# A change to a kernel

A Trainium2 kernel in Tile for eight cores. Each change is traced through the code before it is run; then its result is given, and at the end why.

## The inputs

From the reference program:

~~~python
kernel_name = 'mk_macaron_d1_jaxref_r4_02c34a'
~~~

The reference program's inputs, by name, type and shape, before any split over the cores:

~~~text
L0_attn_x: bfloat16 [8, 512, 256]
L0_attn_Wq: bfloat16 [256, 256]
L0_attn_Wk: bfloat16 [256, 256]
L0_attn_Wv: bfloat16 [256, 256]
L0_attn_Wb: bfloat16 [256, 4]
L0_attn_qc_w: bfloat16 [256, 4]
L0_attn_kc_w: bfloat16 [256, 4]
L0_attn_vc_w: bfloat16 [256, 4]
L0_attn_fir_s: bfloat16 [4, 64, 3]
L0_attn_fir_l: bfloat16 [4, 64, 31]
L0_attn_gW1: bfloat16 [1280, 128]
L0_attn_gb1: bfloat16 [128]
L0_attn_gW2: bfloat16 [128, 4]
L0_attn_gb2: bfloat16 [4]
L0_attn_temp: bfloat16 [4]
L0_attn_eps_floor: bfloat16 [4, 4]
L0_attn_onorm_w: bfloat16 [64]
L0_attn_Wo: bfloat16 [256, 256]
L0_ffn_w1: bfloat16 [256, 1024]
L0_ffn_b1: bfloat16 [1024]
L0_ffn_w2: bfloat16 [1024, 256]
L0_ffn_b2: bfloat16 [256]
~~~

## The kernel

This version passes the check below. Parts that the changes do not touch are left out, as marked.

~~~python
import concourse.bass as bass
import numpy as np
import concourse.tile as tile
from concourse import mybir
F32 = mybir.dt.float32
BF = mybir.dt.bfloat16
I32 = mybir.dt.int32
ACT = mybir.ActivationFunctionType
ALU = mybir.AluOpType
AX = mybir.AxisListType
MAGIC = float(0x5F3759DF)
def input_shard_spec():
    return {"L0_attn_x": (("core_a", "core_b", "hbm"), None, None)}
class Lazy:
    def __init__(self, al, geo, ops=()):
        self.al, self.geo, self.ops = al, geo, ops
    def _do(self, f):
        return Lazy(self.al, f(self.geo), self.ops + (f,))
    def __getitem__(self, i):
        return self._do(lambda a: a[i])
    def rearrange(self, *a, **kw):
        return self._do(lambda x: x.rearrange(*a, **kw))
    def unsqueeze(self, n):
        return self._do(lambda x: x.unsqueeze(n))
    def to_broadcast(self, s):
        return self._do(lambda x: x.to_broadcast(s))
    @property
    def shape(self):
        return self.geo.shape
    def real(self):
        a = self.al.tile[:]
        for f in self.ops:
            a = f(a)
        return a
class Alloc:
    def __init__(self, name, dtype):
        self.name, self.dtype, self.tile, self.bank, self.left = name, dtype, None, None, 0
        self.pe = None
class Node:
    def __init__(self, eng):
        self.eng, self.fns, self.cost, self.lat = eng, [], 0.0, 0.0
        self.deps, self.succ, self.allocs = set(), set(), {}
        self.at, self.tag, self.alt, self.load, self.lead = 0.0, "", None, [], 0.0
class Engine:
    def __init__(self, r, eng, real):
        self.r, self.eng, self.real = r, eng, real
    def __getattr__(self, name):
        f = getattr(self.real, name)
        return lambda *a, **kw: self.r.op(self.eng, name, f, a, kw)
PECOL = 0.0006
DENSE = 700.0
LEAD = 0.0
KEPT = ("pg", "po")
SAME = {"PE": 0.0, "DVE": 0.09, "ACT": 0.09, "Pool": 0.05, "LD": 0.0, "SP": 0.0, "DMA": 0.0}
HOP = {"PE": 0.2, "DVE": 0.1, "ACT": 0.1, "Pool": 0.12, "SP": 0.0, "LD": 0.0, "DMA": 0.0}
class Recorder:
    def __init__(self, nc, ps, geo, nbanks):
        self.nc, self.ps, self.nbanks = nc, ps, nbanks
        self.geo = {F32: geo[:], BF: geo[:].bitcast(BF)}
        self.tensor, self.vector = Engine(self, "PE", nc.tensor), Engine(self, "DVE", nc.vector)
        self.scalar, self.gpsimd = Engine(self, "ACT", nc.scalar), Engine(self, "Pool", nc.gpsimd)
        self.sync = Engine(self, "SP", nc.sync)
        self.any = self
        self.nodes, self.state, self.group = [], {}, None
        self.key, self.row = None, 0
    def copy(self, out, in_, scale=1.0):
        nc = self.nc
        def f(out, in_):
            if self.now == "DVE":
                if scale == 1.0:
                    return nc.vector.tensor_copy(out=out, in_=in_)
                return nc.vector.tensor_scalar(out=out, in0=in_, scalar1=scale, scalar2=None, op0=ALU.mult)
            return nc.scalar.activation(out=out, in_=in_, func=ACT.Copy, scale=scale)
        self.op("ANY", "copy", f, (), {"out": out, "in_": in_})
    def tt(self, out, in0, in1, op):
        def f(out, in0, in1):
            return (self.nc.vector if self.now == "DVE" else self.nc.gpsimd).tensor_tensor(out=out, in0=in0, in1=in1, op=op)
        self.op("ANY", "tt", f, (), {"out": out, "in0": in0, "in1": in1})
    def bank(self, name, dtype=F32):
        return Lazy(Alloc(name, dtype), self.geo[dtype])
    def grp(self, name):
        self.group = name
    def region(self, ap):
        al = None
        if isinstance(ap, Lazy):
# ... lines 86 to 91 left out
        row = int(np.prod(t.shape[1:]))
        p0, f0 = divmod(ap.offset, row)
        idx = np.array([f0])
        for st, n in ap.ap[1:]:
# ... lines 96 to 99 left out
        return name, (4, row * es), (p0 // 32, (p0 + ap.ap[0][1] - 1) // 32 + 1, idx)
    def touch(self, nid, ap, write):
        name, shp, reg = self.region(ap)
        st = self.state.get(name)
        if st is None:
            st = self.state[name] = (np.full(shp, -1, np.int32), [])
        last, readers = st
        node = self.nodes[nid]
# ... lines 108 to 112 left out
        node.deps.update(int(q) for q in np.unique(last[m]) if q >= 0 and q != nid)
# ... lines 114 to 131 left out
    def isap(v):
        return isinstance(v, Lazy) or (hasattr(v, "tensor") and hasattr(v, "ap"))
    def size(self, ap):
        return int(np.prod(ap.shape[1:])) if len(ap.shape) > 1 else 1
    def op(self, eng, name, f, a, kw):
# ... lines 137 to 148 left out
        node.tag = (out.al.name if isinstance(out, Lazy) else out.name)
# ... lines 150 to 156 left out
        geo = [v.geo if isinstance(v, Lazy) else v for v in every]
# ... lines 158 to 166 left out
        elif eng == "DVE":
            node.cost += 0.07 + n * (0.0083 if name == "reciprocal" else self.rate(name, geo))
        elif eng == "ANY":
            if name == "tt":
                node.alt = {"DVE": 0.07 + n * self.rate(name, geo), "Pool": 0.12 + n * 0.0018}
            else:
                node.alt = {"DVE": 0.07 + n * self.rate(name, geo), "ACT": 0.05 + n * 0.00084}
            node.cost = min(node.alt.values())
        elif eng == "ACT":
            node.cost += 0.05 + n * 0.00084 + (0.09 if self.isap(kw.get("bias")) else 0.0)
        elif eng == "Pool":
            node.cost += 0.12 + n * 0.0018
        else:
            node.cost, node.lat = max(0.38, self.move(out)), 3.4
        real = lambda v: v.real() if isinstance(v, Lazy) else v
        node.fns.append(lambda: f(*[real(v) for v in a], **{q: real(v) for q, v in kw.items()}))
    @staticmethod
    def rate(name, geo):
        slow = name in ("tensor_reduce", "transpose") or any(v.dtype in (F32, I32) or any(st == 0 and n > 1 for st, n in v.ap[1:]) for v in geo)
        return 0.00104 if slow else 0.00053
    @staticmethod
    def move(ap):
        run = ap.shape[-1] * 2
        return ap.shape[0] * int(np.prod(ap.shape[1:])) * 2 / 360e3 * (1 if run >= 512 else 2)
    def load(self, out, tm):
        tm[0] += 0.38
        tm[1] = max(tm[1], tm[0] + 1.4) + self.move(out)
        self.nodes.append(Node("LD"))
        self.key = None
        self.touch(len(self.nodes) - 1, out, True)
        self.nodes[-1].at = tm[1] + 1.95
    def custom(self, eng, cost, fn, reads, after=None):
        self.nodes.append(Node(eng))
        self.key = None
        if after is not None:
            self.nodes[-1].deps.add(after)
        for v in reads:
            self.touch(len(self.nodes) - 1, v, False)
        self.nodes[-1].cost = cost
        self.nodes[-1].fns.append(fn)
        return len(self.nodes) - 1
    def issue(self):
# ... lines 209 to 226 left out
        while ready:
# ... lines 228 to 272 left out
            for al in n.allocs:
                if al.tile is None:
                    al.tile = self.ps.tile([128, 512 if al.dtype == F32 else 1024], al.dtype, tag=f"b{al.bank}", name=al.name, bufs=1)
# ... lines 276 to 299 left out
class K:
    def __init__(self, tc, ins, c, w, rec, pw):
        self.tc, self.nc, self.ins, self.c, self.w, self.rec, self.pw = tc, rec, ins, c, self, rec, pw
        self.wp, self.held = w, {}
    def tile(self, shape, dtype, tag, name, bufs=1):
        n, ts = self.held.setdefault(tag, [0, []])
        if len(ts) < bufs:
            ts.append(self.wp.tile(shape, dtype, tag=f"{tag}_{len(ts)}", name=name, bufs=1))
        self.held[tag][0] += 1
        return ts[n % bufs]
    def bank(self, tag, name, dtype=F32):
        return self.rec.bank(name, dtype)
    def warm(self, n, rhs=None):
        if rhs is None:
            rhs = self.ident[:].unsqueeze(1).to_broadcast([128, 4, 128])
        for _ in range(n):
            self.nc.tensor.matmul(self.pw[:], lhsT=self.ident[:], rhs=rhs, start=True, stop=True)
    def rsqrt(self, hf, xe, n, name, sqrt_out=None, last=None):
        nc, w = self.nc, self.w
        t = w.tile([128, n], I32, tag=f"{name}_t{hf}", name=name + "_t")
        y = w.tile([128, n], F32, tag=f"{name}_y{hf}", name=name + "_y")
        g = w.tile([128, n], F32, tag=f"{name}_g{hf}", name=name + "_g")
        a = w.tile([128, n], F32, tag=f"{name}_a{hf}", name=name + "_a")
        nc.vector.tensor_scalar(out=t[:], in0=xe.bitcast(I32), scalar1=1, scalar2=None, op0=ALU.arith_shift_right)
        nc.vector.tensor_scalar(out=y[:].bitcast(I32), in0=t[:], scalar1=-1.0, scalar2=MAGIC, op0=ALU.mult, op1=ALU.add)
        nc.vector.tensor_tensor(out=g[:], in0=xe, in1=y[:], op=ALU.mult)
        for step in range(2):
            nc.vector.scalar_tensor_tensor(out=a[:], in0=y[:], scalar=-0.5, in1=g[:], op0=ALU.mult, op1=ALU.mult)
            if step == 1 and sqrt_out is not None:
                av, gv = a[:], g[:]
                if len(sqrt_out.shape) == 3:
                    av, gv = (q.rearrange("p (a b) -> p a b", a=sqrt_out.shape[1]) for q in (av, gv))
                nc.vector.scalar_tensor_tensor(out=sqrt_out, in0=av, scalar=1.5, in1=gv, op0=ALU.add, op1=ALU.mult)
                return None
            if step == 1 and last is not None:
                yb = w.tile([128, n], last, tag=f"{name}_b{hf}", name=name + "_b")
                nc.vector.scalar_tensor_tensor(out=yb[:], in0=a[:], scalar=1.5, in1=y[:], op0=ALU.add, op1=ALU.mult)
                return yb
            nc.vector.scalar_tensor_tensor(out=y[:], in0=a[:], scalar=1.5, in1=y[:], op0=ALU.add, op1=ALU.mult)
            if step == 0:
                nc.vector.scalar_tensor_tensor(out=g[:], in0=a[:], scalar=1.5, in1=g[:], op0=ALU.add, op1=ALU.mult)
        return y
    def load(self):
        nc, c, ins = self.nc, self.c, self.ins
        tm = [0.0, 0.0]
        def dma(out, in_):
            nc.nc.sync.dma_start(out=out, in_=in_)
            nc.load(out, tm)
        self.x = c.tile([128, 4, 256], BF, name="x")
        xr = ins["L0_attn_x"][0, :, :].rearrange("(i u s) h -> i s u h", i=4, u=32, s=4)
        self.w1 = c.tile([128, 2, 1024], BF, name="w1")
        w1r = ins["L0_ffn_w1"][:, :].rearrange("(k p) f -> p k f", p=128)
        self.b1 = c.tile([8, 128], BF, name="b1")
        self.small = c.tile([16, 128], BF, name="small")
        nc.nc.gpsimd.memset(self.small[:], 0.0)
        self.crow = c.tile([3, 1024], BF, name="crow")
        self.wall = c.tile([128, 2, 772], BF, name="wall")
        self.w2 = c.tile([128, 8, 256], BF, name="w2")
        self.b2 = c.tile([128, 256], BF, name="b2")
# ... lines 359 to 372 left out
        self.fr = c.tile([128, 2, 34], BF, name="fr")
        dma(out=self.fr[:, :, 0:31], in_=ins["L0_attn_fir_l"][:, :, :].rearrange("(a h) d j -> (h d) a j", a=2))
        dma(out=self.fr[:, :, 31:34], in_=ins["L0_attn_fir_s"][:, :, :].rearrange("(a h) d j -> (h d) a j", a=2))
        self.gw1 = c.tile([128, 10, 128], BF, name="gw1")
        dma(out=self.gw1[:], in_=ins["L0_attn_gW1"][:, :].rearrange("(k p) f -> p k f", p=128))
        self.w1h, self.w1st, self.w1br = self.gw1[:, 0:2], self.gw1[:, 2:8], self.gw1[:, 8:10]
# ... lines 379 to 381 left out
        self.w2g = c.tile([128, 4], BF, name="w2g")
        dma(out=self.w2g[:], in_=ins["L0_attn_gW2"][:, :])
        self.gsm = c.tile([128, 24], BF, name="gsm")
# ... lines 385 to 387 left out
        self.wo = c.tile([128, 2, 256], BF, name="wo")
        dma(out=self.wo[:], in_=ins["L0_attn_Wo"][:, :].rearrange("(k p) f -> p k f", p=128))
    def consts(self):
        nc, c = self.nc, self.c
        self.ident = ident = c.tile([128, 128], BF, name="ident")
        nc.gpsimd.memset(ident[:], 0.0)
        nc.gpsimd.affine_select(out=ident[:], in_=ident[:], compare_op=ALU.not_equal, fill=1.0, base=0,
                                pattern=[[-1, 128]], channel_multiplier=1)
        self.mhalf = c.tile([128, 8], F32, name="mhalf")
        nc.gpsimd.memset(self.mhalf[:], -0.5)
    def prep_b1(self):
        nc, c = self.nc, self.c
        p = self.bank("f", "pb1", BF)
        nc.tensor.transpose(out=p[:, 0:8], in_=self.b1[:], identity=self.ident[0:8, 0:8])
        self.b1c = c.tile([128, 8], F32, name="b1c")
        nc.vector.tensor_copy(out=self.b1c[:], in_=p[:, 0:8])
    def consts2(self):
        nc, c, ident = self.nc, self.c, self.ident
        self.permq = c.tile([128, 128], BF, name="permq")
        self.permn = c.tile([128, 128], BF, name="permn")
        nc.vector.tensor_copy(out=self.permn[:].rearrange("p (u s) -> p s u", s=4), in_=ident[:].rearrange("p (s u) -> p s u", s=4))
        nc.vector.tensor_copy(out=self.permq[:].rearrange("p (s u) -> p s u", s=4), in_=ident[:].rearrange("p (u s) -> p s u", s=4))
        self.i4 = c.tile([128, 32], BF, name="i4")
        i4a = c.tile([128, 64], BF, name="i4a")
        nc.vector.tensor_tensor(out=i4a[:], in0=ident[:, 0:64], in1=ident[:, 64:128], op=ALU.add)
        nc.vector.tensor_tensor(out=self.i4[:], in0=i4a[:, 0:32], in1=i4a[:, 32:64], op=ALU.add)
        self.ipat = c.tile([128, 4, 64], BF, name="ipat")
        nc.vector.tensor_copy(out=self.ipat[:], in_=i4a[:].unsqueeze(1).to_broadcast([128, 4, 64]))
        self.maska = c.tile([128, 2, 32], BF, name="maska")
        nc.gpsimd.memset(self.maska[:], -1.0)
        self.maskt = c.tile([128, 128], BF, name="maskt")
# ... lines 419 to 429 left out
    def prep_small2(self):
        nc, c = self.nc, self.c
        p = self.bank("f", "psmall2", BF)
        nc.tensor.transpose(out=p[:, 0:16], in_=self.small[:], identity=self.ident[0:16, 0:16])
        self.cols2 = c.tile([128, 16], F32, name="cols2")
        nc.vector.tensor_copy(out=self.cols2[:], in_=p[:, 0:16])
    def prep_wf(self):
        nc, c = self.nc, self.c
        sel = c.tile([3, 3, 128], BF, name="sel")
        nc.vector.tensor_scalar(out=sel[:], in0=self.ident[0:3, 0:3].unsqueeze(2).to_broadcast([3, 3, 128]), scalar1=0.5, scalar2=None, op0=ALU.mult)
        wcb = c.tile([128, 4, 768], BF, name="wcb")
        cr = self.crow[:].rearrange("o (c j) -> o c j", j=4)
        pv = None
        self.wf = wf = c.tile([128, 2, 4, 772], BF, name="wf")
# ... lines 444 to 459 left out
    def prep_fir(self):
        nc, c = self.nc, self.c
        rev = c.tile([34, 34], BF, name="rev")
# ... lines 463 to 466 left out
        ft = c.tile([34, 2, 128], BF, name="ft")
# ... lines 468 to 470 left out
        nc.scalar.copy(out=ft[:], in_=p[0:34, 0:256].rearrange("p (a b) -> p a b", a=2))
# ... lines 472 to 474 left out
        fv = c.tile([128, 2, 34], BF, name="fv")
        nc.scalar.copy(out=fv[:], in_=p[:, 0:68].rearrange("p (a b) -> p a b", a=2))
        dg = c.tile([128, 2, 34, 32], BF, name="dg")
# ... lines 478 to 480 left out
        self.tl = c.tile([128, 8, 36, 32], BF, tag="tl", name="tl")
        self.ts = c.tile([128, 8, 8, 32], BF, name="ts")
# ... lines 483 to 485 left out
        dd = nc.nc.dram_tensor("fir_taps", [2, 128, 34 * 32], BF)
# ... lines 487 to 493 left out
        self.v = c.tile([128, 8, 136], BF, name="v")
        nc.gpsimd.memset(self.v[:, :, 0:8], 0.0)
    def prep_gate(self):
        nc, c, ident = self.nc, self.c, self.ident
        oneh = c.tile([128, 2, 128], BF, name="oneh")
# ... lines 499 to 501 left out
        rep = c.tile([128, 4, 4, 32], BF, name="rep")
        repd = c.tile([128, 2, 64], BF, name="repd")
# ... lines 504 to 506 left out
        self.w1b = c.tile([128, 3, 2, 128], BF, name="w1b")
        self.w1d = c.tile([128, 2, 128], BF, name="w1d")
# ... lines 509 to 522 left out
        for par in range(2):
            nc.scalar.copy(out=self.w1d[64 * par:64 * par + 64, par, :], in_=p[64 * par:64 * par + 64, 0:128])
        ind = c.tile([128, 6, 8], BF, name="ind")
# ... lines 526 to 534 left out
        wsum = c.tile([8, 128], BF, name="wsum")
        nc.vector.tensor_copy(out=wsum[:], in_=p[0:8, 0:128])
        eh = c.tile([8, 4, 32], BF, name="eh")
        nc.gpsimd.memset(eh[:], 0.0)
        for c0, n, r0 in ((0, 4, 4), (4, 1, 2), (5, 2, 0), (8, 1, 3)):
            nc.gpsimd.tensor_copy(out=eh[:, :, c0:c0 + n], in_=ident[0:8, r0:r0 + n].unsqueeze(1).to_broadcast([8, 4, n]))
        p2 = self.bank("f", "pst2")
        nc.tensor.matmul(p2[:, 0:128], lhsT=eh[:].rearrange("p a b -> p (a b)"), rhs=wsum[:], start=True, stop=True)
        self.wst = c.tile([128, 128], BF, name="wst")
        nc.scalar.copy(out=self.wst[:], in_=p2[:, 0:128])
        t4 = c.tile([128, 4], F32, name="t4")
        nc.vector.tensor_scalar(out=t4[:], in0=self.gsm[:, 4:8], scalar1=0.2, scalar2=10.0, op0=ALU.max, op1=ALU.min)
        self.invt = c.tile([128, 4], F32, name="invt")
        nc.vector.reciprocal(out=self.invt[:], in_=t4[:])
        b2t = c.tile([1, 4, 4], F32, name="b2t")
        nc.vector.tensor_tensor(out=b2t[:], in0=self.gsm[0:1, 0:4].unsqueeze(1).to_broadcast([1, 4, 4]),
                                in1=self.invt[0:1].unsqueeze(2).to_broadcast([1, 4, 4]), op=ALU.mult)
        self.b2r = c.tile([1, 2, 2, 16], BF, name="b2r")
# ... lines 553 to 556 left out
        self.w2t = c.tile([128, 4, 4], BF, name="w2t")
        nc.vector.tensor_tensor(out=self.w2t[:], in0=self.w2g[:].unsqueeze(1).to_broadcast([128, 4, 4]),
                                in1=self.invt[:].unsqueeze(2).to_broadcast([128, 4, 4]), op=ALU.mult)
        self.one = c.tile([1, 128], BF, name="one")
        nc.vector.memset(self.one[:], 1.0)
        self.floor = c.tile([128, 16], F32, name="floor")
        nc.vector.tensor_scalar(out=self.floor[:], in0=self.gsm[:, 8:24], scalar1=1e-7, scalar2=0.1, op0=ALU.max, op1=ALU.min)
        self.wos = c.tile([128, 2, 256], BF, name="wos")
        nc.vector.tensor_scalar(out=self.wos[:], in0=self.wo[:], scalar1=self.cols2[:, 1:2], scalar2=None, op0=ALU.mult)
        self.sall = c.tile([128, 17, 2, 64], BF, name="sall")
        self.hs = c.tile([128, 3, 128], BF, name="hs")
# ... lines 568 to 571 left out
        self.hd = c.tile([128, 2], BF, name="hd")
        nc.gpsimd.memset(self.hd[:], 0.0)
        for par in range(2):
            nc.gpsimd.memset(self.hd[64 * par:64 * par + 64, par:par + 1], 1.0 / 64)
    def layernorm(self, hf, src, name):
        nc, w = self.nc, self.w
        st = w.tile([128, 2, 6], F32, tag=f"ln_st_{hf}", name=name + "_st")
        mv = w.tile([128, 2, 2], F32, tag=f"ln_mv_{hf}", name=name + "_mv")
        r = w.tile([128, 2], F32, tag=f"ln_r_{hf}", name=name + "_r")
# ... lines 581 to 591 left out
        xn = w.tile([128, 2, 256], BF, tag=f"ln_xn_{hf}", name=name + "_xn")
# ... lines 593 to 596 left out
    def ffn(self, hf, xn, name):
# ... lines 598 to 604 left out
        xt = w.tile([128, 2, 256], BF, tag=f"ffn_xt_{hf}", name=name + "_xt")
        nc.any.copy(out=xt[:], in_=ptv)
        h = w.tile([128, 8, 256], BF, tag=f"ffn_h_{hf}", name=name + "_h")
# ... lines 608 to 617 left out
        pys = []
# ... lines 619 to 625 left out
    def ffn1(self, hf):
        nc, w = self.nc, self.w
        src = self.x[:, 2 * hf:2 * hf + 2, :]
        xb = w.tile([128, 2, 256], F32, tag=f"xb_{hf}", name="xb")
# ... lines 630 to 632 left out
        py = yield from self.ffn(hf, xn, "f1")
        yield
        x1 = w.tile([128, 2, 256], F32, tag=f"x1_{hf}", name="x1")
# ... lines 636 to 638 left out
    def proj(self, hf, x1):
        nc, w, c = self.nc, self.w, self.c
        if hf == 0:
            self.xt2 = c.tile([128, 2, 516], BF, name="xt2")
# ... lines 643 to 651 left out
        nc.any.copy(out=xt2[:, :, 4 + 256 * hf:260 + 256 * hf], in_=ptv)
        y = w.tile([128, 2, 768], BF, tag=f"y_{hf}", name="y")
        xe = w.tile([128, 2, 12], F32, tag=f"xe_{hf}", name="xe")
        ss = w.tile([128, 2, 8], F32, tag=f"ss_{hf}", name="ss")
        be = w.tile([128, 2, 4], F32, tag=f"be_{hf}", name="be")
        for i in range(2):
# ... lines 658 to 669 left out
            th = w.tile([128, 772], F32, tag="th", name="th", bufs=2)
# ... lines 671 to 676 left out
            sq = w.tile([128, 512], BF, tag="sq", name="sq", bufs=1)
# ... lines 678 to 685 left out
        sb = w.tile([128, 2, 4], F32, tag=f"sb_{hf}", name="sb")
        nc.vector.tensor_tensor(out=sb[:], in0=be[:], in1=rv[:, :, 8:12], op=ALU.mult)
        sc = w.tile([128, 2, 4], F32, tag=f"sc_{hf}", name="sc")
        nc.vector.tensor_tensor(out=sc[:], in0=sb[:], in1=rv[:, :, 4:8], op=ALU.mult)
        vk = w.tile([128, 2, 2, 4, 64], BF, tag=f"vk_{hf}", name="vk")
        qn = w.tile([128, 2, 256], BF, tag=f"qn_{hf}", name="qn")
# ... lines 692 to 698 left out
    def delta(self, hf, y, vk, qn):
        nc, w = self.nc, self.w
        qt = w.tile([128, 2, 256], BF, tag=f"qt_{hf}", name="qt")
        kt = w.tile([128, 2, 256], BF, tag=f"kt_{hf}", name="kt")
# ... lines 703 to 710 left out
        nc.any.copy(out=kt[:], in_=pv[:, 0])
        nc.any.copy(out=qt[:], in_=pv[:, 1])
        yield
        X = w.tile([128, 2, 2, 4, 32], BF, tag=f"X0_{hf}", name="X0")
        at = w.tile([128, 2, 4, 128], BF, tag=f"at_{hf}", name="at")
# ... lines 716 to 725 left out
        for par in range(2):
# ... lines 727 to 736 left out
        for par in range(2):
# ... lines 738 to 740 left out
        R = w.tile([128, 8, 2, 32], BF, tag=f"R0_{hf}", name="R0")
# ... lines 742 to 747 left out
        nc.scalar.copy(out=R[:, :, 1], in_=px[:, 0:256].rearrange("p (n c) -> p n c", n=8))
        for lev in range(1, 5):
            last = lev == 4
            xl = w.tile([128, 8, 32], BF, tag=f"xl_{hf}", name=f"xl{lev}", bufs=2)
# ... lines 752 to 758 left out
            Rn = w.tile([128, 8, 2, 32], BF, tag=f"R{lev}_{hf}", name=f"R{lev}")
# ... lines 760 to 762 left out
            R = Rn
        pT = R[:, :, 0]
        yield
        uw = w.tile([128, 2, 4, 128], BF, tag=f"uw_{hf}", name="uw")
# ... lines 767 to 778 left out
        mb = w.tile([128, 8, 256], BF, tag=f"ffn_h_{hf}", name="mb")
        mb = mb[:].rearrange("p a b -> p (a b)").rearrange("p (b n t c) -> p b n t c", b=4, n=4, t=2)
        for b0 in (0, 2):
# ... lines 782 to 819 left out
        q2 = w.tile([128, 2, 256], BF, tag=f"q2_{hf}", name="q2")
        nc.any.copy(out=q2[:], in_=pwv)
# ... lines 822 to 848 left out
        ot = w.tile([128, 2, 256], BF, tag=f"ot_{hf}", name="ot")
        nc.vector.tensor_copy(out=ot[:], in_=pov)
        otsq = w.tile([128, 2, 256], BF, tag=f"otsq_{hf}", name="otsq")
        nc.scalar.activation(out=otsq[:], in_=pov, func=ACT.Square)
        return ot, otsq
    def fir(self, hf, y):
        nc, w, v = self.nc, self.w, self.v
        u0 = 8 + 64 * hf
        tm = w.tile([128, 4, 2, 256], BF, tag=f"tm_{hf}", name="tm")
# ... lines 858 to 860 left out
        nc.any.copy(out=tm[:, 3].rearrange("p i c -> p (i c)"), in_=pv[:])
        for i in range(2):
            nc.vector.transpose(out=v[:, :, u0 + 32 * i:u0 + 32 * i + 32], in_=tm[:, 3, i].rearrange("p (g c) -> p g c", g=8))
        fb = w.tile([128, 2, 8, 64], BF, tag=f"fb_{hf}", name="fb")
        sq = w.tile([128, 3, 8, 64], BF, tag="fsq", name="fsq", bufs=1)
# ... lines 866 to 871 left out
        nc.any.copy(out=fb[:, 1], in_=pl[:].rearrange("p (g u) -> p g u", g=8))
# ... lines 873 to 878 left out
        nc.any.copy(out=fb[:, 0], in_=pf[:].rearrange("p (g u) -> p g u", g=8))
        nc.scalar.activation(out=sq[:, 0], in_=pf[:].rearrange("p (g u) -> p g u", g=8), func=ACT.Square)
        srcs = (fb[:, 0], fb[:, 1], v[:, :, u0:u0 + 64])
        nc.any.tt(out=sq[:, 2], in0=srcs[2], in1=srcs[2], op=ALU.mult)
# ... lines 883 to 887 left out
        for j in (2, 1, 0):
            for gg in range(2):
                nc.tensor.matmul(pss[:, 0:256].rearrange("p (h u) -> p h u", h=4), lhsT=self.hs[:, j, :],
                                 rhs=sq[:, j].rearrange("p (h g) u -> p g h u", g=2)[:, gg], start=n == 0, stop=n == 5)
                n += 1
        ssq = w.tile([128, 8, 32], F32, tag=f"ssq_{hf}", name="ssq")
        nc.vector.transpose(out=ssq[:], in_=pss[:, 0:256].rearrange("p (h u) -> p h u", u=32))
        xe = w.tile([128, 8, 4], F32, tag=f"gxe_{hf}", name="gxe")
        nc.vector.tensor_scalar(out=xe[:], in0=ssq[:, :, 0:4], scalar1=1e-8, scalar2=None, op0=ALU.max)
        stat = w.tile([128, 4, 2, 32], BF, tag=f"stat_{hf}", name="stat")
        nc.gpsimd.memset(stat[:], 0.0)
        self.rsqrt(hf, xe[:].rearrange("p a b -> p (a b)"), 32, "gr", sqrt_out=stat[:, :, :, 5:9].rearrange("p h i r -> p (h i) r"))
        m1 = w.tile([128, 24, 32], BF, tag="m1", name="m1", bufs=1)
        m2 = w.tile([128, 24, 16], BF, tag="m2", name="m2", bufs=1)
        ta, tb = (tm[:, b0:b1].rearrange("p b i (h d) -> p (b i h) d", h=4) for b0, b1 in ((0, 2), (3, 4)))
        nc.vector.tensor_tensor(out=m1[:, 0:16], in0=ta[:, :, 0:32], in1=ta[:, :, 32:64], op=ALU.max)
        nc.vector.tensor_tensor(out=m1[:, 16:24], in0=tb[:, :, 0:32], in1=tb[:, :, 32:64], op=ALU.max)
        nc.vector.tensor_tensor(out=m2[:], in0=m1[:, :, 0:16], in1=m1[:, :, 16:32], op=ALU.max)
        for b, n in ((0, 0), (1, 1), (3, 2)):
            nc.vector.tensor_reduce(out=stat[:, :, :, b].rearrange("p h i -> p i h"), in_=m2[:, 8 * n:8 * n + 8].rearrange("p (i h) d -> p i h d", i=2), axis=AX.X, op=ALU.max)
        return fb, tm, stat
    def gate(self, hf, firs, ot, x1):
        nc, w, v = self.nc, self.w, self.v
        fb, tm, stat = firs
# ... lines 912 to 919 left out
        nc.any.copy(out=tm[:, 2], in_=pdv)
        md = w.tile([128, 2, 4, 32], BF, tag=f"md_{hf}", name="md")
        tv = tm[:, 2].rearrange("p i (h d) -> p i h d", h=4)
        nc.vector.tensor_tensor(out=md[:], in0=tv[:, :, :, 0:32], in1=tv[:, :, :, 32:64], op=ALU.max)
        nc.vector.tensor_reduce(out=stat[:, :, :, 2].rearrange("p h i -> p i h"), in_=md[:], axis=AX.X, op=ALU.max)
        yield
        pss = self.bank(hf, "pss")
# ... lines 927 to 929 left out
        xe = w.tile([128, 8], F32, tag=f"dxe_{hf}", name="dxe")
        yield
        nc.vector.tensor_scalar(out=xe[:], in0=pss[:, 0:8], scalar1=1e-8, scalar2=None, op0=ALU.max)
        self.rsqrt(hf, xe[:], 8, "dr", sqrt_out=stat[:, :, :, 4].rearrange("p h i -> p i h"))
        stt = w.tile([128, 4, 2, 32], BF, tag=f"statT_{hf}", name="statT")
        nc.vector.transpose(out=stt[:], in_=stat[:])
        xv = self.xt2[:, :, 4 + 256 * hf:260 + 256 * hf].rearrange("p k (i u s) -> p k s i u", i=2, s=4)
        hm = w.tile([128, 4, 2, 4, 32], BF, tag="hm", name="hm", bufs=1)
        pg = [self.bank("f" if s < 2 else hf, "pg") for s in range(4)]
        self.rec.grp(f"pgx{hf}")
        for s in range(4):
            for k in range(2):
                nc.tensor.matmul(pg[s][:, 0:256].rearrange("p (h i u) -> p h i u", h=4, i=2), lhsT=self.w1h[:, k, :],
                                 rhs=xv[:, k, s].unsqueeze(1).to_broadcast([128, 4, 2, 32]), start=k == 0, stop=False, skip_group_check=True)
        for gg in range(2):
            for j in (2, 1, 0):
                self.rec.grp(f"pgf{hf}{j}{gg}")
                for s in range(4):
                    sl = slice(32 * s, 32 * s + 32)
                    rhs = v[sl, :, u0:u0 + 64] if j == 2 else fb[sl, j]
                    nc.tensor.matmul(pg[s][:, 0:256].rearrange("p (h u) -> p h u", h=4), lhsT=self.w1b[sl, j, gg, :],
                                     rhs=rhs.rearrange("p (h g) u -> p g h u", g=2)[:, gg], start=False, stop=False, skip_group_check=True)
        self.rec.grp(f"pgd{hf}")
        for s in range(4):
            sl = slice(32 * s, 32 * s + 32)
            for par in range(2):
                nc.tensor.matmul(pg[s][:, 0:256].rearrange("p (c q i u) -> p q c i u", c=2, q=2, i=2)[:, par], lhsT=self.w1d[:, par, :],
                                 rhs=ot[:].rearrange("p c (i t) -> p c i t", i=2)[:, :, :, sl], start=False, stop=False, skip_group_check=True)
        self.rec.grp(f"pgs{hf}")
        for s in range(4):
            sl = slice(32 * s, 32 * s + 32)
            nc.tensor.matmul(pg[s][:, 0:256], lhsT=self.wst[sl, :], rhs=stt[sl].rearrange("p h i u -> p (h i u)"),
                             start=False, stop=True, skip_group_check=True)
        self.rec.grp(None)
        yield
        for s in range(4):
            nc.scalar.activation(out=hm[:, :, :, s, :], in_=pg[s][:, 0:256].rearrange("p (h i u) -> p h i u", h=4, i=2), func=ACT.Gelu, bias=self.cols2[:, 0:1])
        pl = self.bank(hf, "plog")
        for part in range(2):
            nc.tensor.matmul(pl[:, 0:32], lhsT=self.one[:], rhs=self.b2r[0:1, part].rearrange("p a b -> p (a b)"), start=part == 0, stop=False, skip_group_check=True)
        for i in range(2):
            for h in range(4):
                nc.tensor.matmul(pl[:, 16 * i + 4 * h:16 * i + 4 * h + 4], lhsT=hm[:, h, i].rearrange("p s u -> p (s u)"), rhs=self.w2t[:, h, :],
                                 start=False, stop=i == 1 and h == 3, skip_group_check=True)
        yield
        z = w.tile([128, 8, 4], F32, tag=f"z_{hf}", name="z")
        plv = pl[:, 0:32].rearrange("p (n b) -> p n b", b=4)
        mx = w.tile([128, 8], F32, tag=f"zmx_{hf}", name="zmx")
        nc.vector.tensor_reduce(out=mx[:], in_=plv, axis=AX.X, op=ALU.max)
        nc.vector.tensor_tensor(out=z[:], in0=plv, in1=mx[:].unsqueeze(2).to_broadcast([128, 8, 4]), op=ALU.subtract)
        th = w.tile([128, 8, 4], F32, tag=f"zth_{hf}", name="zth")
        nc.scalar.activation(out=th[:], in_=z[:], func=ACT.Tanh, scale=0.5)
        yield
        den = w.tile([128, 8, 4], F32, tag=f"zden_{hf}", name="zden")
        nc.vector.tensor_scalar(out=den[:], in0=th[:], scalar1=-1.0, scalar2=1.0, op0=ALU.mult, op1=ALU.add)
        nc.vector.reciprocal(out=den[:], in_=den[:])
        e = w.tile([128, 8, 4], F32, tag=f"ze_{hf}", name="ze")
        nc.vector.scalar_tensor_tensor(out=e[:], in0=th[:], scalar=1.0, in1=den[:], op0=ALU.add, op1=ALU.mult)
        yield
        sm = w.tile([128, 8], F32, tag=f"zsm_{hf}", name="zsm")
        fl = w.tile([128, 8, 4], F32, tag=f"zfl_{hf}", name="zfl")
        nc.vector.tensor_reduce(out=sm[:], in_=e[:], axis=AX.X, op=ALU.add)
        nc.vector.tensor_tensor(out=fl[:].rearrange("p (i h) b -> p i h b", i=2), in0=self.floor[:].rearrange("p (h b) -> p h b", h=4).unsqueeze(1).to_broadcast([128, 2, 4, 4]),
                                in1=sm[:].rearrange("p (i h) -> p i h", i=2).unsqueeze(3).to_broadcast([128, 2, 4, 4]), op=ALU.mult)
        e2 = w.tile([128, 8, 4], BF, tag=f"ze2_{hf}", name="ze2")
# ... lines 995 to 997 left out
        s2 = w.tile([128, 8], F32, tag=f"zs2_{hf}", name="zs2")
        os_ = w.tile([128, 2, 4], F32, tag=f"oss_{hf}", name="oss")
        o = w.tile([128, 2, 256], BF, tag=f"o_{hf}", name="o")
        for i in range(2):
            yield
            pr = w.tile([128, 4, 256], BF, tag="pr", name="pr", bufs=2)
            for b0, n in ((0, 1), (1, 1), (2, 2)):
                nc.any.tt(out=pr[:, b0:b0 + n].rearrange("p b (h d) -> p b h d", h=4), in0=tm[:, b0:b0 + n, i].rearrange("p b (h d) -> p b h d", h=4),
                          in1=e[:, 4 * i:4 * i + 4, b0:b0 + n].rearrange("p h b -> p b h").unsqueeze(3).to_broadcast([128, n, 4, 64]), op=ALU.mult)
            p2 = w.tile([128, 2, 256], BF, tag=f"pr2_{hf}", name="pr2", bufs=2)
            nc.any.tt(out=p2[:], in0=pr[:, 0:2], in1=pr[:, 2:4], op=ALU.add)
            nc.any.tt(out=o[:, i], in0=p2[:, 0], in1=p2[:, 1], op=ALU.add)
            yield
            sq = w.tile([128, 256], BF, tag=f"osq_{hf}", name="osq")
            nc.scalar.activation(out=sq[:], in_=o[:, i], func=ACT.Square)
            nc.vector.tensor_reduce(out=os_[:, i], in_=sq[:].rearrange("p (h d) -> p h d", h=4), axis=AX.X, op=ALU.add)
        yield
        nc.vector.tensor_reduce(out=s2[:], in_=e[:], axis=AX.X, op=ALU.add)
        nc.vector.scalar_tensor_tensor(out=s2[:], in0=s2[:], scalar=1e-5, in1=s2[:], op0=ALU.mult, op1=ALU.mult)
        oe = w.tile([128, 8], F32, tag=f"oe_{hf}", name="oe")
        nc.vector.scalar_tensor_tensor(out=oe[:], in0=os_[:].rearrange("p a b -> p (a b)"), scalar=1.0 / 64, in1=s2[:], op0=ALU.mult, op1=ALU.add)
        rr = self.rsqrt(hf, oe[:], 8, "or", last=BF)
        yield
        on = w.tile([128, 2, 256], BF, tag=f"on_{hf}", name="on")
        for i in range(2):
            nc.any.tt(out=on[:, i].rearrange("p (h d) -> p h d", h=4), in0=o[:, i].rearrange("p (h d) -> p h d", h=4),
                      in1=rr[:, 4 * i:4 * i + 4].unsqueeze(2).to_broadcast([128, 4, 64]), op=ALU.mult)
        pot = self.bank(hf, "pot", BF)
        potv = pot[:, 0:512].rearrange("p (c t) -> p c t", c=2)
        for i in range(2):
            for ct in range(2):
                nc.tensor.transpose(out=potv[:, ct, 128 * i:128 * i + 128], in_=on[:, i, 128 * ct:128 * ct + 128], identity=self.ident[:])
        yield
        ont = w.tile([128, 2, 256], BF, tag=f"ont_{hf}", name="ont")
        nc.any.copy(out=ont[:], in_=potv)
        yield
        pys = [self.bank(hf, "pwo") for _ in range(2)]
        for i in range(2):
            for ct in range(2):
                nc.tensor.matmul(pys[i][:, 0:256], lhsT=ont[:, ct, 128 * i:128 * i + 128], rhs=self.wos[:, ct, :], start=ct == 0, stop=ct == 1)
        yield
        x2 = w.tile([128, 2, 256], F32, tag=f"x2_{hf}", name="x2")
        for i in range(2):
            nc.vector.tensor_tensor(out=x2[:, i], in0=x1[:, i], in1=pys[i][:, 0:256], op=ALU.add)
        return x2
    def ffn2(self, hf, x2):
        nc, w = self.nc, self.w
        xb = w.tile([128, 2, 256], F32, tag=f"xb_{hf}", name="xb")
        for i in range(2):
            nc.any.tt(out=xb[:, i], in0=x2[:, i], in1=self.b2h[:], op=ALU.add)
        for i in range(2):
            st = w.tile([128, 6], F32, tag=f"ln3_st_{hf}{i}", name="ln3_st")
            mv = w.tile([128, 2], F32, tag=f"ln3_mv_{hf}{i}", name="ln3_mv")
            r = w.tile([128, 1], F32, tag=f"ln3_r_{hf}{i}", name="ln3_r")
            nc.vector.bn_stats(out=st[:], in_=x2[:, i, :])
            nc.vector.bn_aggr(out=mv[:], in_=st[:])
            nc.gpsimd.tensor_scalar(out=r[:], in0=mv[:, 1:2], scalar1=1e-5, scalar2=0.0, op0=ALU.add, op1=ALU.add)
            nc.gpsimd.tensor_tensor(out=r[:], in0=r[:], in1=self.mhalf[:, 0:1], op=ALU.pow)
            xn = w.tile([128, 2, 256], BF, tag=f"ln_xn_{hf}", name="ln3_xn")[:, i]
            nc.vector.tensor_scalar(out=xn, in0=x2[:, i, :], scalar1=mv[:, 0:1], scalar2=r[:], op0=ALU.subtract, op1=ALU.mult)
            pt = self.bank(hf, "f2_pt", BF)
            for kk in range(2):
                nc.tensor.transpose(out=pt[:, 128 * kk:128 * kk + 128], in_=xn[:, 128 * kk:128 * kk + 128], identity=self.ident[:])
            xt = w.tile([128, 2, 256], BF, tag=f"ffn_xt_{hf}", name="f2_xt")[:, i]
            nc.any.copy(out=xt, in_=pt[:, 0:256])
            h = w.tile([128, 8, 256], BF, tag=f"ffn_h_{hf}", name="f2_h")[:, :, 128 * i:128 * i + 128]
            for fp in range(2):
                pm = self.bank(hf, "f2_pm")
                nc.tensor.matmul(pm[:].rearrange("p (f t) -> p f t", f=4), lhsT=self.b1[:], rhs=self.ident[0:8, 4 * fp:4 * fp + 4].unsqueeze(2).to_broadcast([8, 4, 128]),
                                 start=True, stop=False, skip_group_check=True)
                for ff in range(4):
                    f = 4 * fp + ff
                    for kk in range(2):
                        nc.tensor.matmul(pm[:, 128 * ff:128 * ff + 128], lhsT=self.w1[:, kk, 128 * f:128 * f + 128], rhs=xt[:, 128 * kk:128 * kk + 128],
                                         start=False, stop=ff == 3 and kk == 1, skip_group_check=True)
                nc.scalar.activation(out=h[:, 4 * fp:4 * fp + 4, :], in_=pm[:].rearrange("p (f t) -> p f t", f=4), func=ACT.Gelu)
            py = self.bank(hf, "f2_py")
            for f in range(8):
                nc.tensor.matmul(py[:, 0:256], lhsT=h[:, f, :], rhs=self.w2[:, f, :], start=f == 0, stop=f == 7)
            out = w.tile([128, 256], BF, tag=f"outt_{hf}{i}", name="outt")
            nc.vector.scalar_tensor_tensor(out=out[:], in0=py[:, 0:256], scalar=0.5, in1=xb[:, i], op0=ALU.mult, op1=ALU.add)
            self.sent = self.rec.custom("DMA", 3.0, (lambda o, i: lambda: self.emit(self, hf, i, o))(out, i), [out[:]], self.sent)
        if hf == 0:
            self.rec.nodes[self.sent].lead = LEAD
def drain(g):
    while True:
        try:
            next(g)
        except StopIteration as e:
            return e.value
def compute(tc, ins, emit):
    eng = mybir.EngineType
    with tc.tile_pool(name="c", bufs=1) as c, tc.tile_pool(name="w", bufs=1) as w, \
            tc.tile_pool(name="ps", bufs=1, space=bass.MemoryType.PSUM) as ps:
        pw = ps.tile([128, 512], F32, tag="pw", name="pw", bufs=1)
        rec = Recorder(tc.nc, ps, pw, 7)
        k = K(tc, ins, c, w, rec, pw)
        k.emit, k.sent = emit, None
        nc = rec
        k.load()
        k.consts()
        k.warm(14)
        k.prep_b1()
        k.b2h = c.tile([128, 256], F32, name="b2h")
        nc.gpsimd.tensor_scalar(out=k.b2h[:], in0=k.b2[:], scalar1=0.5, scalar2=0.0, op0=ALU.mult, op1=ALU.add)
        k.consts2()
        k.prep_wf()
        k.prep_fir()
        k.prep_small2()
        k.prep_gate()
        for hf in range(2):
            x1 = drain(k.ffn1(hf))
            pr = drain(k.proj(hf, x1))
            firs = drain(k.fir(hf, pr[0]))
            ot = drain(k.delta(hf, *pr))
            x2 = drain(k.gate(hf, firs, ot, x1))
            k.ffn2(hf, x2)
        with tc.manual_schedule(engines={eng.PE, eng.DVE, eng.Activation, eng.Pool}):
            rec.pw = pw
            wide = k.ident[:].unsqueeze(1).to_broadcast([128, 4, 128])
            rec.filler = lambda: tc.nc.tensor.matmul(pw[:], lhsT=k.ident[:], rhs=wide, start=True, stop=True)
            rec.issue()
def kernel(tc, ins, outs):
# ... lines 1121 to 1123 left out
    def emit(k, hf, i, o):
        n = 2 * hf + i
        if n == 0:
            box["every"] = [k.c.tile([128, 4, 8, 256], BF, tag="tl", name="every")]
# ... lines 1128 to 1140 left out
~~~

## The check

Each version is built for the chip and then run in the instruction-level simulator with its race detector on. The run must end, and the outputs must be finite and agree with the reference within bounds. A version can fail by a data race, a semaphore race, a deadlock, NaN or inf, wrong values, a read of memory that it has not written, or a refusal by the build. The simulator fills memory that was never written with NaN and refuses most reads of bytes that still belong to an earlier tile. Tile gives a tile its slot at its first write; tiles of one tag take their slots in the order in which the code first writes them, while other ready work may be reordered; a deadlock over slots is found when the kernel is built.

## Change 1, to the kernel above

~~~diff
--- before.py
+++ after.py
@@ -175,14 +175,14 @@
         elif eng == "ACT":
             node.cost += 0.05 + n * 0.00084 + (0.09 if self.isap(kw.get("bias")) else 0.0)
         elif eng == "Pool":
-            node.cost += 0.12 + n * 0.0018
+            node.cost += 0.12 + n * (0.16 if kw.get("op") == ALU.pow else 0.0018)
         else:
             node.cost, node.lat = max(0.38, self.move(out)), 3.4
         real = lambda v: v.real() if isinstance(v, Lazy) else v
         node.fns.append(lambda: f(*[real(v) for v in a], **{q: real(v) for q, v in kw.items()}))
     @staticmethod
     def rate(name, geo):
-        slow = name in ("tensor_reduce", "transpose") or any(v.dtype in (F32, I32) or any(st == 0 and n > 1 for st, n in v.ap[1:]) for v in geo)
+        slow = name in ("tensor_reduce", "transpose") or any(v.dtype in (F32, I32) or v.ap[-1][0] == 0 for v in geo)
         return 0.00104 if slow else 0.00053
     @staticmethod
     def move(ap):
@@ -395,6 +395,8 @@
                                 pattern=[[-1, 128]], channel_multiplier=1)
         self.mhalf = c.tile([128, 8], F32, name="mhalf")
         nc.gpsimd.memset(self.mhalf[:], -0.5)
+        self.phalf = c.tile([128, 32], F32, name="phalf")
+        nc.gpsimd.memset(self.phalf[:], 0.5)
     def prep_b1(self):
         nc, c = self.nc, self.c
         p = self.bank("f", "pb1", BF)
@@ -538,8 +540,12 @@
         nc.gpsimd.memset(eh[:], 0.0)
         for c0, n, r0 in ((0, 4, 4), (4, 1, 2), (5, 2, 0), (8, 1, 3)):
             nc.gpsimd.tensor_copy(out=eh[:, :, c0:c0 + n], in_=ident[0:8, r0:r0 + n].unsqueeze(1).to_broadcast([8, 4, n]))
+        eb = c.tile([1, 4, 32], BF, name="eb")
+        nc.gpsimd.memset(eb[:], 0.0)
+        nc.gpsimd.memset(eb[:, :, 9:10], 1.0)
         p2 = self.bank("f", "pst2")
-        nc.tensor.matmul(p2[:, 0:128], lhsT=eh[:].rearrange("p a b -> p (a b)"), rhs=wsum[:], start=True, stop=True)
+        nc.tensor.matmul(p2[:, 0:128], lhsT=eh[:].rearrange("p a b -> p (a b)"), rhs=wsum[:], start=True, stop=False)
+        nc.tensor.matmul(p2[:, 0:128], lhsT=eb[:].rearrange("p a b -> p (a b)"), rhs=self.small[0:1, :], start=False, stop=True)
         self.wst = c.tile([128, 128], BF, name="wst")
         nc.scalar.copy(out=self.wst[:], in_=p2[:, 0:128])
         t4 = c.tile([128, 4], F32, name="t4")
@@ -896,7 +902,8 @@
         nc.vector.tensor_scalar(out=xe[:], in0=ssq[:, :, 0:4], scalar1=1e-8, scalar2=None, op0=ALU.max)
         stat = w.tile([128, 4, 2, 32], BF, tag=f"stat_{hf}", name="stat")
         nc.gpsimd.memset(stat[:], 0.0)
-        self.rsqrt(hf, xe[:].rearrange("p a b -> p (a b)"), 32, "gr", sqrt_out=stat[:, :, :, 5:9].rearrange("p h i r -> p (h i) r"))
+        nc.gpsimd.memset(stat[:, :, :, 9:10], 1.0)
+        nc.gpsimd.tensor_tensor(out=stat[:, :, :, 5:9].rearrange("p h i r -> p (h i) r"), in0=xe[:], in1=self.phalf[:].rearrange("p (a b) -> p a b", b=4), op=ALU.pow)
         m1 = w.tile([128, 24, 32], BF, tag="m1", name="m1", bufs=1)
         m2 = w.tile([128, 24, 16], BF, tag="m2", name="m2", bufs=1)
         ta, tb = (tm[:, b0:b1].rearrange("p b i (h d) -> p (b i h) d", h=4) for b0, b1 in ((0, 2), (3, 4)))
@@ -930,40 +937,41 @@
         xe = w.tile([128, 8], F32, tag=f"dxe_{hf}", name="dxe")
         yield
         nc.vector.tensor_scalar(out=xe[:], in0=pss[:, 0:8], scalar1=1e-8, scalar2=None, op0=ALU.max)
-        self.rsqrt(hf, xe[:], 8, "dr", sqrt_out=stat[:, :, :, 4].rearrange("p h i -> p i h"))
+        nc.gpsimd.tensor_tensor(out=stat[:, :, :, 4].rearrange("p h i -> p i h"), in0=xe[:].rearrange("p (i h) -> p i h", i=2), in1=self.phalf[:, 0:8].rearrange("p (i h) -> p i h", i=2), op=ALU.pow)
         stt = w.tile([128, 4, 2, 32], BF, tag=f"statT_{hf}", name="statT")
         nc.vector.transpose(out=stt[:], in_=stat[:])
         xv = self.xt2[:, :, 4 + 256 * hf:260 + 256 * hf].rearrange("p k (i u s) -> p k s i u", i=2, s=4)
         hm = w.tile([128, 4, 2, 4, 32], BF, tag="hm", name="hm", bufs=1)
-        pg = [self.bank("f" if s < 2 else hf, "pg") for s in range(4)]
+        pgb = [self.bank("f", "pg") for _ in range(2)]
+        pg = [pgb[s // 2][:, 256 * (s % 2):256 * (s % 2) + 256] for s in range(4)]
         self.rec.grp(f"pgx{hf}")
         for s in range(4):
             for k in range(2):
-                nc.tensor.matmul(pg[s][:, 0:256].rearrange("p (h i u) -> p h i u", h=4, i=2), lhsT=self.w1h[:, k, :],
-                                 rhs=xv[:, k, s].unsqueeze(1).to_broadcast([128, 4, 2, 32]), start=k == 0, stop=False, skip_group_check=True)
+                nc.tensor.matmul(pg[s].rearrange("p (h i u) -> p h i u", h=4, i=2), lhsT=self.w1h[:, k, :],
+                                 rhs=xv[:, k, s].unsqueeze(1).to_broadcast([128, 4, 2, 32]), start=k == 0 and s % 2 == 0, stop=False, skip_group_check=True)
         for gg in range(2):
             for j in (2, 1, 0):
                 self.rec.grp(f"pgf{hf}{j}{gg}")
                 for s in range(4):
                     sl = slice(32 * s, 32 * s + 32)
                     rhs = v[sl, :, u0:u0 + 64] if j == 2 else fb[sl, j]
-                    nc.tensor.matmul(pg[s][:, 0:256].rearrange("p (h u) -> p h u", h=4), lhsT=self.w1b[sl, j, gg, :],
+                    nc.tensor.matmul(pg[s].rearrange("p (h u) -> p h u", h=4), lhsT=self.w1b[sl, j, gg, :],
                                      rhs=rhs.rearrange("p (h g) u -> p g h u", g=2)[:, gg], start=False, stop=False, skip_group_check=True)
         self.rec.grp(f"pgd{hf}")
         for s in range(4):
             sl = slice(32 * s, 32 * s + 32)
             for par in range(2):
-                nc.tensor.matmul(pg[s][:, 0:256].rearrange("p (c q i u) -> p q c i u", c=2, q=2, i=2)[:, par], lhsT=self.w1d[:, par, :],
+                nc.tensor.matmul(pg[s].rearrange("p (c q i u) -> p q c i u", c=2, q=2, i=2)[:, par], lhsT=self.w1d[:, par, :],
                                  rhs=ot[:].rearrange("p c (i t) -> p c i t", i=2)[:, :, :, sl], start=False, stop=False, skip_group_check=True)
         self.rec.grp(f"pgs{hf}")
         for s in range(4):
             sl = slice(32 * s, 32 * s + 32)
-            nc.tensor.matmul(pg[s][:, 0:256], lhsT=self.wst[sl, :], rhs=stt[sl].rearrange("p h i u -> p (h i u)"),
-                             start=False, stop=True, skip_group_check=True)
+            nc.tensor.matmul(pg[s], lhsT=self.wst[sl, :], rhs=stt[sl].rearrange("p h i u -> p (h i u)"),
+                             start=False, stop=s % 2 == 1, skip_group_check=True)
         self.rec.grp(None)
         yield
-        for s in range(4):
-            nc.scalar.activation(out=hm[:, :, :, s, :], in_=pg[s][:, 0:256].rearrange("p (h i u) -> p h i u", h=4, i=2), func=ACT.Gelu, bias=self.cols2[:, 0:1])
+        for q in range(2):
+            nc.scalar.activation(out=hm[:].rearrange("p h i s u -> p s (h i) u")[:, 2 * q:2 * q + 2], in_=pgb[q][:].rearrange("p (s n u) -> p s n u", s=2, n=8), func=ACT.Gelu)
         pl = self.bank(hf, "plog")
         for part in range(2):
             nc.tensor.matmul(pl[:, 0:32], lhsT=self.one[:], rhs=self.b2r[0:1, part].rearrange("p a b -> p (a b)"), start=part == 0, stop=False, skip_group_check=True)
@@ -996,49 +1004,41 @@
         e = e2
         yield
         s2 = w.tile([128, 8], F32, tag=f"zs2_{hf}", name="zs2")
-        os_ = w.tile([128, 2, 4], F32, tag=f"oss_{hf}", name="oss")
+        nc.vector.tensor_reduce(out=s2[:], in_=e[:], axis=AX.X, op=ALU.add)
+        nc.vector.scalar_tensor_tensor(out=s2[:], in0=s2[:], scalar=1e-5, in1=s2[:], op0=ALU.mult, op1=ALU.mult)
+        os_ = w.tile([128, 8], F32, tag=f"oss_{hf}", name="oss")
+        oe = w.tile([128, 8], F32, tag=f"oe_{hf}", name="oe")
+        rr = w.tile([128, 8], BF, tag=f"orr_{hf}", name="orr")
         o = w.tile([128, 2, 256], BF, tag=f"o_{hf}", name="o")
+        on = w.tile([128, 2, 256], BF, tag=f"on_{hf}", name="on")
+        ont = w.tile([128, 2, 2, 128], BF, tag=f"ont_{hf}", name="ont")
+        x2 = w.tile([128, 2, 256], F32, tag=f"x2_{hf}", name="x2")
         for i in range(2):
             yield
+            hs = slice(4 * i, 4 * i + 4)
             pr = w.tile([128, 4, 256], BF, tag="pr", name="pr", bufs=2)
             for b0, n in ((0, 1), (1, 1), (2, 2)):
                 nc.any.tt(out=pr[:, b0:b0 + n].rearrange("p b (h d) -> p b h d", h=4), in0=tm[:, b0:b0 + n, i].rearrange("p b (h d) -> p b h d", h=4),
-                          in1=e[:, 4 * i:4 * i + 4, b0:b0 + n].rearrange("p h b -> p b h").unsqueeze(3).to_broadcast([128, n, 4, 64]), op=ALU.mult)
+                          in1=e[:, hs, b0:b0 + n].rearrange("p h b -> p b h").unsqueeze(3).to_broadcast([128, n, 4, 64]), op=ALU.mult)
             p2 = w.tile([128, 2, 256], BF, tag=f"pr2_{hf}", name="pr2", bufs=2)
             nc.any.tt(out=p2[:], in0=pr[:, 0:2], in1=pr[:, 2:4], op=ALU.add)
             nc.any.tt(out=o[:, i], in0=p2[:, 0], in1=p2[:, 1], op=ALU.add)
             yield
-            sq = w.tile([128, 256], BF, tag=f"osq_{hf}", name="osq")
-            nc.scalar.activation(out=sq[:], in_=o[:, i], func=ACT.Square)
-            nc.vector.tensor_reduce(out=os_[:, i], in_=sq[:].rearrange("p (h d) -> p h d", h=4), axis=AX.X, op=ALU.add)
-        yield
-        nc.vector.tensor_reduce(out=s2[:], in_=e[:], axis=AX.X, op=ALU.add)
-        nc.vector.scalar_tensor_tensor(out=s2[:], in0=s2[:], scalar=1e-5, in1=s2[:], op0=ALU.mult, op1=ALU.mult)
-        oe = w.tile([128, 8], F32, tag=f"oe_{hf}", name="oe")
-        nc.vector.scalar_tensor_tensor(out=oe[:], in0=os_[:].rearrange("p a b -> p (a b)"), scalar=1.0 / 64, in1=s2[:], op0=ALU.mult, op1=ALU.add)
-        rr = self.rsqrt(hf, oe[:], 8, "or", last=BF)
-        yield
-        on = w.tile([128, 2, 256], BF, tag=f"on_{hf}", name="on")
-        for i in range(2):
+            sq = w.tile([128, 2, 256], BF, tag=f"osq_{hf}", name="osq")[:, i]
+            nc.scalar.activation(out=sq, in_=o[:, i], func=ACT.Square)
+            nc.vector.tensor_reduce(out=os_[:, hs], in_=sq.rearrange("p (h d) -> p h d", h=4), axis=AX.X, op=ALU.add)
+            nc.vector.scalar_tensor_tensor(out=oe[:, hs], in0=os_[:, hs], scalar=1.0 / 64, in1=s2[:, hs], op0=ALU.mult, op1=ALU.add)
+            nc.gpsimd.tensor_tensor(out=rr[:, hs], in0=oe[:, hs], in1=self.mhalf[:, 0:4], op=ALU.pow)
             nc.any.tt(out=on[:, i].rearrange("p (h d) -> p h d", h=4), in0=o[:, i].rearrange("p (h d) -> p h d", h=4),
-                      in1=rr[:, 4 * i:4 * i + 4].unsqueeze(2).to_broadcast([128, 4, 64]), op=ALU.mult)
-        pot = self.bank(hf, "pot", BF)
-        potv = pot[:, 0:512].rearrange("p (c t) -> p c t", c=2)
-        for i in range(2):
+                      in1=rr[:, hs].unsqueeze(2).to_broadcast([128, 4, 64]), op=ALU.mult)
+            pot = self.bank(hf, "pot", BF)
             for ct in range(2):
-                nc.tensor.transpose(out=potv[:, ct, 128 * i:128 * i + 128], in_=on[:, i, 128 * ct:128 * ct + 128], identity=self.ident[:])
-        yield
-        ont = w.tile([128, 2, 256], BF, tag=f"ont_{hf}", name="ont")
-        nc.any.copy(out=ont[:], in_=potv)
-        yield
-        pys = [self.bank(hf, "pwo") for _ in range(2)]
-        for i in range(2):
+                nc.tensor.transpose(out=pot[:, 128 * ct:128 * ct + 128], in_=on[:, i, 128 * ct:128 * ct + 128], identity=self.ident[:])
+            nc.any.copy(out=ont[:, i].rearrange("p c t -> p (c t)"), in_=pot[:, 0:256])
+            py = self.bank(hf, "pwo")
             for ct in range(2):
-                nc.tensor.matmul(pys[i][:, 0:256], lhsT=ont[:, ct, 128 * i:128 * i + 128], rhs=self.wos[:, ct, :], start=ct == 0, stop=ct == 1)
-        yield
-        x2 = w.tile([128, 2, 256], F32, tag=f"x2_{hf}", name="x2")
-        for i in range(2):
-            nc.vector.tensor_tensor(out=x2[:, i], in0=x1[:, i], in1=pys[i][:, 0:256], op=ALU.add)
+                nc.tensor.matmul(py[:, 0:256], lhsT=ont[:, i, ct, :], rhs=self.wos[:, ct, :], start=ct == 0, stop=ct == 1)
+            nc.vector.tensor_tensor(out=x2[:, i], in0=x1[:, i], in1=py[:, 0:256], op=ALU.add)
         return x2
     def ffn2(self, hf, x2):
         nc, w = self.nc, self.w
~~~

### Trace

1. Hunks in order.
- Cost lines: a Pool `pow` term and a new `rate` test. Numbers for the recorder only.
- `consts`: `phalf`, [128,32] F32, filled with 0.5.
- `prep_gate`: `eb`, [1,4,32] BF, and a second matmul into `p2`.
- `fir`: `stat[..., 9:10]` set to 1.0; the "gr" `rsqrt` becomes a Pool `pow`.
- `gate`: the "dr" `rsqrt` becomes a Pool `pow`; `pg` goes from four banks to two; start/stop flags change; two Gelu calls replace four, without bias.
- Tail of `gate`: `s2` moves up; `oss`, `oe`, `orr`, `on`, `ont`, `osq`, `pot`, `pwo` and `x2` are handled per `i`.

2. Cost lines. `kw.get("op") == ALU.pow` is a plain comparison, and `kw.get("op")` gives None for calls without `op`. `v.ap[-1][0] == 0` reads the last step. Both alter priorities and engine choice, not the recorded dependencies. How `issue` uses them is left out.

3. `phalf` and the first `pow`. `xe` is [128,8,4] F32, clamped at 1e-8. `phalf` as `"p (a b) -> p a b", b=4` is [128,8,4]. The output `stat[:, :, :, 5:9]` has h step 64 and i step 32, so `(h i)` merges to 8 and the shape is [128,8,4]. All operands are in SBUF, legal for GpSimd. The old call returned `g*(a+1.5)`, the square root, and exponent 0.5 gives the same. The memset of `phalf` is recorded in `consts`, ahead of the reader, through the same recorder. Partition ranges are equal, so each Q7 core reads what it wrote itself. Closed.

4. The second `pow`. Previously `sqrt_out` had three dimensions and the rearrange used `a=2`, hence [128,2,4]. Now `in0` and `in1` are `"p (i h) -> p i h", i=2`, both [128,2,4], and the output is `"p h i -> p i h"`. Index order is unchanged. `xe` is produced by VectorE from PSUM into SBUF, so GpSimd touches no PSUM. Closed.

5. Is the removed Gelu bias restored exactly once? `eb` is zero except index 9 of each 32-block. The K=1 matmul adds `small[0, n]` to `wst[32a+9, n]`. `cols2[:, 0:1]` was the transpose of the same row `small[0]`. `eh` fills rows 0–3, 4, 5–6 and 8, so row 9 was zero. After the 32×32 transpose, `stt[32s+9]` holds `stat[..., 9]`, which is 1.0. Each `s` runs one K=32 `wst` matmul, so the bias enters once. The second `p2` matmul has start=False on the same columns and follows the first by the write dependency. Both start at partition 0, so they use one row position. Closed.

6. `has_written` with two regions in a bank. `pgb[0]` carries s=0 in columns 0:256 and s=1 in 256:512; `pgb[1]` carries s=2 and s=3. In `pgx`: s=0,k=0 has start=True and clears the bank; s=0,k=1 adds; s=1,k=0 has start=False and finds clear bits, so it overwrites; s=1,k=1 adds. s=2 and s=3 repeat this in the other bank. The Trainium skill, on PSUM, allows exactly this: `first_mm` on the first matmul only, with disjoint columns. It depends on the order inside group `pgx`; the merging code in `op` is left out, though `fns` is a list and `grp` names all eight matmuls. The values are right in that order.

7. Do the row tiles still keep apart? The lines in `pgf`:
`nc.tensor.matmul(pg[s]..., lhsT=self.w1b[sl, j, gg, :], rhs=...[sl]...)` with `sl = slice(32*s, 32*s+32)`.
These are K=32 matmuls at row tiles 0, 32, 64 and 96, issued one after another.
First trip, gg=0, j=2: s=0 at row tile 0 writes `pgb[0]` columns 0:256; s=1 at row tile 32 writes `pgb[0]` columns 256:512; s=2 at row 64 and s=3 at row 96 both write `pgb[1]`. A middle trip, gg=0, j=0, and the last, gg=1, j=0, use the same assignment.
All outputs cover 128 partitions, so every quadrant is shared. Before the change each `s` had its own bank, so row tile s met only bank s.

8. Does anything order s=0 against s=1? Columns 0:256 and 256:512 are disjoint, and between two TensorE matmuls only queue order remains. The Trainium skill, on TensorE, states that matmuls in distinct row groups run concurrently, with starts about 4 ns apart; in-order completion does not stop that overlap. On PSUM it states that different row tiles cannot access one bank at the same time, that software must synchronise them, and that two such writes of one tiling mode into one bank × quadrant raise a collision, with 256 columns here well above the four quoted. Disjoint columns do not help, since the unit is bank × quadrant.

9. Could intervening work separate them? Inside a `pgf` group the four `s` follow directly. In `pgs` the same pattern occurs: `lhsT=self.wst[sl, :]`, s=0 then s=1 into `pgb[0]`, with no wait between. The K=128 matmuls in `pgx` and `pgd` use the full array and do not split the `s` pairs. The collision is met in the first `pgf` group of hf=0, and again in each later group. No printed line closes it.

10. Gelu views. `hm` has h step 256, i step 128, s step 32; `(h i)` merges to 8 with step 128, giving [128,2,8,32] after slicing. The input `"p (s n u)"`, s=2, n=8, gives u=32, and 512 columns are one bank. Both halves have been written by then. Closed.

11. Tail. `s2` reads `e2` after `e = e2`. `oe[:, hs]`, `rr[:, hs]` and `mhalf[:, 0:4]` are all [128,4]. `osq` is one [128,2,256] tile sliced by `i`. `ont[:, i, ct, :]` is [128,128], filled from `pot[:, 0:256]` in (c t) order. `x2` takes `py[:, 0:256]` per `i`. Every name has a writer before its reader. Space growth is small: about 1 KiB for `osq`, less the dropped `rsqrt` tiles.

12. Weighing. Arithmetic, shapes and written bits hold. One fault stands: row tiles s and s+1 write one PSUM bank concurrently without order, on every schedule that keeps the group together. Whether the detector models row tiles is the remaining doubt. The forecast is a PSUM bank conflict, reported as a data race in the gate matmuls.

Verdict before the run: it fails with a data race (chance of passing: 36 in 100).

### Result

The version failed with a data race.

~~~text
concourse.bass_interp.WorkerRaceCondition: Worker process crashed during simulation: 1 (exit code 1), 2 (exit code 1), 3 (exit code 1), 4 (exit code 1), 5 (exit code 1), 6 (exit code 1), 7 (exit code 1), 8 (exit code 1)
Worker 1 raised bass_rust.PsumBankConflict: PSUM bank conflict (core 0): PE WRITE(pg_930) and the earlier PE WRITE(pg_930) both use PSUM bank 1, partitions 0-31, and nothing orders them: the earlier instruction is PE instruction #2146 and engine PE is only synchronized with PE instructions through #2064. PSUM collision: two Tensor Engine matmuls from different row tiles (stationary operands at SBUF partitions 0 and 32, tiling mode 32x128) write the same PSUM bank quadrant (partitions 0-127 and 0-127) without ordering. The PE array runs different row tiles of one tiling mode concurrently; on tr [cut]
Prior Instruction I-1871 :  PE Matmult out=[dt.float32@pg_930_set:[[512, 128], [1, 256]]] in=[dt.bfloat16@v_166_set+8:[[1088, 32], [272, 4], [1, 64]], dt.bfloat16@w1b_171_set+512:[[768, 32], [1, 128]]] start_tensor_calc=False stop_tensor_calc=False tile_size=(32, 128) tile_position=(0, 0) ldweights=False  layer=timed_kernel
Current Instruction I-1872 :  PE Matmult out=[dt.float32@pg_930_set+256:[[512, 128], [1, 256]]] in=[dt.bfloat16@v_166_set+34824:[[1088, 32], [272, 4], [1, 64]], dt.bfloat16@w1b_171_set+25088:[[768, 32], [1, 128]]] start_tensor_calc=False stop_tensor_calc=False tile_size=(32, 128) tile_position=(32, 0) ldweights=False  layer=timed_kernel
Prior Instruction Traceback:
File "kernel.py", line 1139, in kernel
compute(tc, ins, emit)
File "kernel.py", line 1119, in compute
rec.issue()
File "kernel.py", line 286, in issue
n.ins.append(f())
File "kernel.py", line 182, in <lambda>
~~~

## Trying a fix

Steps 7 to 9 found it: PE writes I-1871 and I-1872, row tiles 0 and 32, share `pg_930` in PSUM bank 1. `pg` needs one bank per row tile; two banks cannot separate four, and reordering the trips orders nothing.

~~~diff
--- before.py
+++ after.py
@@ -943,11 +943,10 @@
         xv = self.xt2[:, :, 4 + 256 * hf:260 + 256 * hf].rearrange("p k (i u s) -> p k s i u", i=2, s=4)
         hm = w.tile([128, 4, 2, 4, 32], BF, tag="hm", name="hm", bufs=1)
-        pgb = [self.bank("f", "pg") for _ in range(2)]
-        pg = [pgb[s // 2][:, 256 * (s % 2):256 * (s % 2) + 256] for s in range(4)]
+        pg = [self.bank("f" if s < 2 else hf, "pg")[:, 0:256] for s in range(4)]
         self.rec.grp(f"pgx{hf}")
         for s in range(4):
             for k in range(2):
                 nc.tensor.matmul(pg[s].rearrange("p (h i u) -> p h i u", h=4, i=2), lhsT=self.w1h[:, k, :],
-                                 rhs=xv[:, k, s].unsqueeze(1).to_broadcast([128, 4, 2, 32]), start=k == 0 and s % 2 == 0, stop=False, skip_group_check=True)
+                                 rhs=xv[:, k, s].unsqueeze(1).to_broadcast([128, 4, 2, 32]), start=k == 0, stop=False, skip_group_check=True)
         for gg in range(2):
             for j in (2, 1, 0):
@@ -968,9 +967,9 @@
             sl = slice(32 * s, 32 * s + 32)
             nc.tensor.matmul(pg[s], lhsT=self.wst[sl, :], rhs=stt[sl].rearrange("p h i u -> p (h i u)"),
-                             start=False, stop=s % 2 == 1, skip_group_check=True)
+                             start=False, stop=True, skip_group_check=True)
         self.rec.grp(None)
         yield
-        for q in range(2):
-            nc.scalar.activation(out=hm[:].rearrange("p h i s u -> p s (h i) u")[:, 2 * q:2 * q + 2], in_=pgb[q][:].rearrange("p (s n u) -> p s n u", s=2, n=8), func=ACT.Gelu)
+        for s in range(4):
+            nc.scalar.activation(out=hm[:, :, :, s, :], in_=pg[s].rearrange("p (h i u) -> p h i u", h=4, i=2), func=ACT.Gelu)
         pl = self.bank(hf, "plog")
         for part in range(2):
~~~

Each row tile now writes its own bank, so overlapping row tiles never meet in one. Each bank's first matmul clears its bits and the later ones add. The bias still enters through `eb`, so the four Gelu calls need none. Four `pg` banks out of 7 is the count that passed before the change. The remaining risk is the left-out bank assignment beside the per-`i` tail, or a fault in the Pool `pow` calls hidden so far; both seem small. Chance of passing: 86 in 100.

The patched version passed the check.

The run confirms that four `pg` banks close the conflict, and that the Pool `pow` calls, the `eb` fold and the per-`i` tail pass beside them; the patched version was not run on a chip. It is a cure without added ordering. It gives up the packing into two banks and the two merged Gelu calls. "`pg` needs one bank per row tile" holds for unordered writes; ordering the row tiles would also do. No hunk was tested alone.

## Why change 1 failed

The deciding rule stands in the Trainium skill's PSUM page and in the message: different row tiles of one tiling mode may not write one bank quadrant without an order. Before the change, `pg` held four banks, one for each `s`, so row tile s met only its own. A chip would be harmed too: the PSUM page gives error 1004 for such writes at four or more fp32 columns per matmul; these have 256. This kernel on a chip: not run.

The trace in hindsight. Steps 7 and 8 decided it: they paired `s=0` with `s=1` in the first `pgf` group and applied the row-tile rule. Step 6's "The values are right in that order" concerns written bits only, and rests partly on left-out lines of `op`.

The doubt in step 12, "Whether the detector models row tiles", is settled: the message names the row tiles and their tiling mode.

The `eb` bias fold, the three new Pool `pow` calls (two into `stat`, one into `rr`) and the rest of the per-`i` tail stay in the patched version, which passed. No second fault was named.

To carry over. When a change packs matmul outputs into fewer PSUM banks, check the start partition of each stationary operand that spans fewer than 128 partitions: matmuls of one tiling mode from different row tiles need different banks, different quadrants of a bank, or an ordering. Disjoint columns are not enough.
